# A change to a kernel

A Trainium2 kernel in raw Bass. Each change is traced through the code before it is run; then its result is given, and at the end why.

## The inputs

From the reference program:

~~~python
kernel_name = 'mk_gps_d2_gnn_r32_a1d1ba'
~~~

The reference program's inputs, by name, type and shape:

~~~text
x: float32 [3125, 256]
src: int32 [50000]
dst: int32 [50000]
edge_attr_3: float32 [50000, 3]
L0_gnn_W: float32 [256, 256]
L0_gnn_a_src: float32 [8, 32]
L0_gnn_a_dst: float32 [8, 32]
L0_gnn_edge_W: float32 [256, 3]
L0_gnn_edge_b: float32 [256]
L0_gnn_bias: float32 [256]
L0_mix_wq: float32 [256, 256]
L0_mix_wk: float32 [256, 256]
L0_mix_wv: float32 [256, 256]
L0_mix_wo: float32 [256, 256]
L0_mix_bo: float32 [256]
L0_mix_ln_k_g: float32 [64]
L0_mix_ln_k_b: float32 [64]
L0_mix_ln_v_g: float32 [64]
L0_mix_ln_v_b: float32 [64]
L0_ffn_gate_w: float32 [256, 8]
L0_ffn_gate_b: float32 [8]
L0_ffn_w1: float32 [8, 256, 1024]
L0_ffn_b1: float32 [8, 1024]
L0_ffn_w2: float32 [8, 1024, 256]
L0_ffn_b2: float32 [8, 256]
L1_gnn_W1: float32 [256, 512]
L1_gnn_att_src1: float32 [4, 128]
L1_gnn_att_dst1: float32 [4, 128]
L1_gnn_b1: float32 [512]
L1_gnn_W2: float32 [512, 256]
L1_gnn_att_src2: float32 [1, 256]
L1_gnn_att_dst2: float32 [1, 256]
L1_gnn_b2: float32 [256]
L1_mix_W_qkv: float32 [256, 384]
L1_mix_W_out: float32 [128, 256]
L1_mix_b_out: float32 [256]
L1_ffn_router_w: float32 [32, 256]
L1_ffn_router_b: float32 [32]
L1_ffn_W1: float32 [32, 256, 64]
L1_ffn_b1: float32 [32, 64]
L1_ffn_W2: float32 [32, 64, 256]
L1_ffn_b2: float32 [32, 256]
~~~

## The kernel

This version passes the check below. Parts that the changes do not touch are left out, as marked.

~~~python
from contextlib import ExitStack
import concourse.bass as bass
from concourse import mybir
F32 = mybir.dt.float32
BF16 = mybir.dt.bfloat16
I32 = mybir.dt.int32
FP8 = mybir.dt.float8e4
ALU = mybir.AluOpType
ACT = mybir.ActivationFunctionType
AX = mybir.AxisListType.X
P = 128
N = 3125
D = 256
E = 50000
NT = -(-N // P)
NLAST = N - (NT - 1) * P
NPAD = NT * P
U = 5
EB = 256
NB = -(-E // EB)
W = NB + NT - 1
SUB = EB // P
WS = W * SUB
WC = 2
# ... lines 25 to 30 left out
E0, F0 = 8, 1024
CAP = -(-5 * N // (4 * E0))
H1, DH1 = 4, 128
E1, F1 = 32, 64
# ... lines 35 to 41 stand in the diff
ROW0 = H0 * (DH0 + 1)
J1 = 20
STAGED = [w for w in range(W) if w % 10 in (2, 5, 8)]
# ... lines 45 to 50 left out
class Program:
    def __init__(self, nc, stack):
        self.nc, self.stack, self.used = nc, stack, []
    def sbuf(self, name, shape, dt=F32):
        return self.stack.enter_context(self.nc.sbuf_tensor(name, shape, dt))
    def dram(self, name, shape, dt=F32):
        return self.nc.dram_tensor(name, shape, dt, kind="Internal").ap()
class Stage:
    def __init__(self, prog, name):
        self.prog, self.nc, self.name = prog, prog.nc, name
# ... lines 61 to 63 left out
    def sem(self, name):
        s = self.nc.alloc_semaphore(f"{self.name}_{name}")
        self.sems.append(s)
        return s
    def sem_sw(self, name):
        return self.nc.alloc_semaphore(f"{self.name}_{name}")
    def sbuf(self, name, shape, dt=F32):
        return self.stack.enter_context(self.nc.sbuf_tensor(f"{self.name}_{name}", shape, dt))
    def psum(self, name, shape, dt=F32):
# ... lines 73 to 88 left out
        self.prog.used = self.sems
# ... lines 90 to 97 left out
def aligned(engine, first, last):
    return engine.bass.Fori(first, last, engines=[engine.engine], head_slot={engine.engine: 0})
class Steps:
    def __init__(self, engine, sem):
        self.engine, self.sem, self.n = engine, sem, 0
# ... lines 103 to 114 left out
    part = slice(c * U, (c + 1) * U)
# ... lines 116 to 127 left out
    part = slice(c * U, (c + 1) * U)
# ... lines 129 to 131 left out
def chunk_norm(act, K, T, c, s_var, s_std, s_rstd, s_xn):
    part = slice(c * U, (c + 1) * U)
# ... lines 134 to 136 left out
    for t in range(c * U, (c + 1) * U):
        act.activation(K.xn[:, t, :], K.x[:, t, :], ACT.Identity, scale=T["rstd"][:, t:t + 1], bias=T["shift"][:, t:t + 1]).then_inc(s_xn, 1)
def items_project_l0(prog, K, A):
    with Stage(prog, "items") as st:
# ... lines 141 to 144 left out
        R = DH0 + 1
# ... lines 146 to 148 left out
        XR, HR = 3, 3
# ... lines 150 to 154 left out
        ones = st.sbuf("ones", [P, P])
# ... lines 156 to 185 left out
        last = carve(9)
        pen = carve(10).rearrange("p c e -> p (c e)").bitcast(BF16)[:, 0:WC * EB].rearrange("p (c e) -> p c e", c=WC)
        pen_tail = st.sbuf("pen_tail", [P, (WSP - WS) + 1], BF16)
        xn = K.xn[:, :, :].rearrange("p t d -> p (t d)")[:, 11 * WC * EB:11 * WC * EB + XR * D].rearrange("p (r d) -> p r d", r=XR)
# ... lines 190 to 197 left out
        s_xn, s_across, s_xt, s_h, s_hout, s_adout, s_one, s_table = (
            st.sem(n) for n in ("xn", "across", "xt", "h", "hout", "adout", "one", "table"))
# ... lines 200 to 208 left out
        s_rows = st.sem("rows")
# ... lines 210 to 213 left out
        s_turn = st.sem("turn")
# ... lines 215 to 222 left out
        def _(sp):
# ... lines 224 to 229 left out
            sp.dma_start(K.x[0:NLAST, NT - 1, :], x[(NT - 1) * P:N, :]).then_inc(s_x, 16)
# ... lines 231 to 234 left out
            sp.dma_start(key_flat[0:1].unsqueeze(0), guard[:, :]).then_inc(s_shift, 16)
            sp.dma_start(key_flat[1 + WS * P:2 + WS * P].unsqueeze(0), guard[:, :]).then_inc(s_shift, 16)
            sp.wait_ge(s_gather, 16 * 5 * WC)
            sp.wait_ge(s_key, 1)
            sp.dma_start(key_flat[1:1 + WS * P].rearrange("(c p e) -> p c e", c=WC, p=WP), key[:, :, :]).then_inc(s_shift, 16)
            sp.wait_ge(s_shift, 48)
            sp.dma_start(key_prev[:, :, :], key_flat[0:WS * P].rearrange("(c p e) -> p c e", c=WC, p=WP)).then_inc(s_rows, 16)
            sp.dma_start(key_next[:, :, :], key_flat[2:2 + WS * P].rearrange("(c p e) -> p c e", c=WC, p=WP)).then_inc(s_rows, 16)
# ... lines 243 to 248 left out
            sp.dma_start(K.pen[0:WS * P].rearrange("(c p e) -> p c e", c=WC, p=WP), pen[:, :, :]).then_inc(s_store, 16)
            sp.dma_start(K.pen[WS * P:WSP * P].rearrange("(p j) -> p j", p=P), pen_tail[:, 0:WSP - WS]).then_inc(s_store, 16)
            sp.dma_start(K.pen[WSP * P:WSP * P + 1].unsqueeze(0), pen_tail[0:1, WSP - WS:]).then_inc(s_store, 16)
# ... lines 252 to 267 left out
        def _(act):
# ... lines 269 to 273 left out
            def norm(t):
                if t >= XR:
                    act.wait_ge(s_across, t - XR + 1)
                act.activation(xn[:, t % XR, :], K.x[:, t, :], ACT.Identity, scale=T["rstd"][:, t:t + 1], bias=T["shift"][:, t:t + 1]).then_inc(s_xn, 1)
# ... lines 278 to 292 left out
        def _(pool):
# ... lines 294 to 300 left out
            pool.iota(K.iota_row[:, :], [[1, P]], base=0, channel_multiplier=0, allow_small_or_imprecise_dtypes=True).then_inc(s_const, 1)
# ... lines 302 to 307 left out
            for c in range(WC):
                at = [bass.IndirectOffsetOnAxis(ap=b_col[:, c, a:a + 1], axis=0) for a in range(3)]
                pool.indirect_dma_start(gdst[:, c, :], None, K.dst_s, at[0]).then_inc(s_gather, 16)
                pool.indirect_dma_start(gsrc[:, c, :], None, K.src_s, at[0]).then_inc(s_gather, 16)
                for a in range(3):
                    pool.indirect_dma_start(gattr[:, c, a, :], None, K.attr_s, at[a]).then_inc(s_gather, 16)
            pool.wait_ge(s_gather, 16 * 5 * WC)
        @block.vector
        def _(dve):
# ... lines 317 to 343 left out
            for a in range(2):
                dve.tensor_tensor(att_w[:, a, :, :], w[:, :, 0:D], att[:, a, :].unsqueeze(1).broadcast_to([P, 2, D]), ALU.mult).then_inc(s_mul, 1)
# ... lines 346 to 389 left out
        def _(pe):
            pe.wait_ge(s_count, 1)
            pe.wait_ge(s_dve, 1)
            pe.matmul(ps_total, lhsT=ones[:, :], rhs=count[:, :], start=True, stop=True).then_inc(s_total, 1)
            pe.wait_ge(s_ident, 2)
            def turn(r, rows):
                pe.wait_ge(s_srcf, r + 1)
                for c in range(WC):
                    for s in range(SUB):
                        ins = pe.transpose(ps_turn[:, r, c * SUB + s, :], rows[:, c, s * P:(s + 1) * P], K.ident[0:WP, 0:WP])
                ins.then_inc(s_turn, 1)
# ... lines 401 to 409 left out
            for t in range(NT):
# ... lines 411 to 414 left out
                pe.transpose(ps_x[:, t % 2, P:D], xn[:, t % XR, P:D], K.ident[:, :]).then_inc(s_across, 1)
# ... lines 416 to 423 left out
def order_edges(prog, K, A):
# ... lines 425 to 427 left out
    with Stage(prog, "order") as st:
        here = K.xn[:, 0:2, :].rearrange("p t d -> p (t d)")[:, 0:L].bitcast(I32)
        after = K.xn[:, 2:4, :].rearrange("p t d -> p (t d)")[:, 0:L].bitcast(I32)
# ... lines 431 to 433 left out
        ones = st.sbuf("ones", [P, P])
# ... lines 435 to 467 left out
        def _(pool):
            pool.memset(ones[:, :], 1.0).then_inc(s_tri, 1)
# ... lines 470 to 475 left out
            with pool.If(unsorted > 0):
                pool.wait_ge(s_copy, 48)
                for turn, (pi, ai, po, ao) in enumerate(((A["pair"], A["attr_rows"], K.pair_a, K.attr_a),
# ... lines 479 to 483 left out
                    with pool.Fori(0, L) as b:
# ... lines 485 to 492 left out
                        pool.indirect_dma_start(po, at, pair[:, :], None).then_inc(s_sent, 16)
                        pool.indirect_dma_start(ao, at, attr[:, :], None).then_inc(s_sent, 16)
                        pool.wait_ge(s_sent, 32 * (L * turn + b + 1))
                        pool.nop(nofuse=True).then_inc(s_step, 1)
# ... lines 497 to 499 left out
                for a, out in enumerate((K.src_s, K.dst_s)):
                    pool.dma_start(out.rearrange("b e -> (b e)").rearrange("(p j) -> p j", p=P), planes[:, a, :].bitcast(I32)).then_inc(s_store, 16)
# ... lines 502 to 507 left out
        def _(pe):
            pe.wait_ge(s_tri, 3)
            pe.wait_ge(s_fall, 1)
            pe.matmul(ps_f[:, :], lhsT=ones[:, :], rhs=fall[:, :], start=True, stop=True).then_inc(s_sum, 1)
            pe.wait_ge(s_flag, 1)
            unsorted = pe.value_load(flag[0:1, 0:1], min_val=0, max_val=SLOTS)
            with pe.If(unsorted > 0):
                with pe.Fori(0, 4 * L) as b:
                    pe.wait_ge(s_hot, b + 1)
                    pe.matmul(ps_b[:, :], lhsT=tri[:, :], rhs=hot[:, :], start=True, stop=True)
                    pe.matmul(ps_n[:, :], lhsT=ones[:, :], rhs=hot[:, :], start=True, stop=True).then_inc(s_mm, 1)
            pe.nop(nofuse=True)
        @block.vector
        def _(dve):
# ... lines 522 to 529 left out
            with dve.If(unsorted > 0):
                def one_hot(turn, b, n):
# ... lines 532 to 539 left out
                    dve.tensor_scalar(hot[:, :], digit_id[:, :], digit[:, 0:1], None, ALU.is_equal).then_inc(s_hot, 1)
                    dve.wait_ge(s_mm, n + 1)
                dve.sem_inc(s_used, 1)
                for turn in range(2):
                    dve.memset(count[:, :], 0.0)
                    dve.drain()
                    with dve.Fori(0, L) as b:
# ... lines 547 to 550 left out
                        dve.nop(nofuse=True).then_inc(s_used, 1)
# ... lines 552 to 555 left out
                    with dve.Fori(0, L) as b:
# ... lines 557 to 567 left out
                        dve.nop(nofuse=True).then_inc(s_used, 1)
                dve.wait_ge(s_load, 16 * (2 * L + 2))
                for a in range(2):
                    dve.tensor_copy(planes[:, a, :].bitcast(I32), pairs[:, :, a]).then_inc(s_split, 1)
# ... lines 572 to 583 left out
def linear_attention_l0(prog, K, A):
    with Stage(prog, "mix0") as st:
# ... lines 586 to 589 left out
        rows = flat[:, U * 2 * D:U * 2 * D + QR * GS * (ROW0 + H0)].rearrange("p (q k r) -> p q k r", q=QR, k=GS)
# ... lines 591 to 605 left out
        R = ENC_ROWS
# ... lines 607 to 652 left out
        def _(pool):
            st.clear_stale(pool)
            for g in range(EARLY0):
# ... lines 656 to 658 left out
                for k in range(GS):
                    pool.indirect_dma_start(rows[:, q, k, :], None, K.table0[:, :],
                                            bass.IndirectOffsetOnAxis(ap=K.src_col[:, g * GS + k:g * GS + k + 1], axis=0)).then_inc(s_gath[q], 16)
# ... lines 662 to 721 left out
        def _(dve):
# ... lines 723 to 726 left out
            for c in range(NT // U):
# ... lines 728 to 732 left out
                dve.tensor_tensor(part, part, gmean[:, :].unsqueeze(2).broadcast_to([P, groups, MD]), ALU.subtract).then_inc(s_cen, 1)
# ... lines 734 to 788 left out
def edge_scores_l0(prog, K, A):
    H, C = H0, C0
    with Stage(prog, "score0") as st:
        G, Q, U2, QR = 2, 5, 2, 6
        GS = G * SUB
        R = ENC_ROWS
# ... lines 795 to 803 left out
        rows = K.arena_b[:, 0:QR * GS * (ROW0 + H)].rearrange("p (q k r) -> p q k r", q=QR, k=GS)
# ... lines 805 to 808 left out
        s_hot, s_fin, s_copied, s_one, s_en, s_hd, s_enc, s_prod, s_red = (
            st.sem(n) for n in ("hot", "fin", "copied", "one", "en", "hd", "enc", "prod", "red"))
        s_kept = [st.sem(f"kept{q}") for q in range(QR)]
        turns = W // (G * Q)
# ... lines 813 to 850 left out
        def _(pool):
            st.clear_stale(pool)
            for n in range(late):
                g, q = EARLY0 + n, n % QR
                if n >= QR:
                    pool.wait_ge(s_copied, n - QR + 1)
                    pool.wait_ge(s_kept[q], 16 * (n // QR))
                for k in range(GS):
                    pool.indirect_dma_start(rows[:, q, k, :], None, K.table0[:, :],
                                            bass.IndirectOffsetOnAxis(ap=K.src_col[:, g * GS + k:g * GS + k + 1], axis=0)).then_inc(s_gath[q], 16)
# ... lines 861 to 882 left out
        def _(act):
# ... lines 884 to 889 left out
            def sources(n):
                g, q = EARLY0 + n, n % QR
                act.wait_ge(s_gath[q], gathered[q] + 16 * GS * (n // QR + 1))
                act.activation(al2[:, g * GS:(g + 1) * GS, :], rows[:, q, :, ROW0:ROW0 + H], ACT.Copy).then_inc(s_copied, 1)
# ... lines 894 to 900 left out
        def _(dve):
            def one_hot(i, q):
# ... lines 903 to 905 left out
                dve.tensor_scalar(hot[:, q, :], rel[:, q, :], K.iota_part[:, 0:1], None, ALU.is_equal).then_inc(s_hot, 1)
# ... lines 907 to 916 left out
            def turn(i, tail=False):
                for q in range(Q):
                    if q + 2 < Q:
                        one_hot(i, q + 2)
                    elif not tail:
                        one_hot(i + 1, q + 2 - Q)
                    for m in range(G):
                        scores(i, q, m)
# ... lines 925 to 932 left out
            dve.wait_ge(s_copied, late)
# ... lines 934 to 951 left out
def gather_rows(pool, K, table, rows, windows, s_free):
    Q = rows.shape[1]
    for n, w in enumerate(windows):
# ... lines 955 to 957 left out
        for s in range(SUB):
            pool.indirect_dma_start(rows[:, q, s, :], None, table,
                                    bass.IndirectOffsetOnAxis(ap=K.src_col[:, w * SUB + s:w * SUB + s + 1], axis=0)).then_inc(K.gath[q], 16)
def store_rows(queue, K, kept, first, rows, count, s_free):
    Q = rows.shape[1]
# ... lines 963 to 972 left out
def edge_scores_l1(prog, K, name, H, C, RW, table, kept, A):
    with Stage(prog, name) as st:
        G, Q, QL = 2, 5, 10
        GS = G * SUB
        T3 = NT + 3
        TN = NT + 1
        al = K.al[:, 0:WS * H].rearrange("p (s h) -> p s h", h=H)
        flat = K.xn[:, :, :].rearrange("p t d -> p (t d)")
        hot_bits = st.sbuf("hot", [P, QL, G * EB], BF16)
        hot = hot_bits[:, :, :].bitcast(FP8).rearrange("p q (m a e) -> p q m a e", m=G, a=2)
        spare = K.arena_a[:, K.arena_a.shape[1] - WS * T3 // 2:] if H == 1 else K.arena_b[:, 0:WS * T3 // 2]
        pick = spare.bitcast(BF16).rearrange("p (k n) -> p k n", n=T3)
        at = WS * H1
        cols = 3 * TN if H == 1 else H * T3
        prod = flat[:, at:at + Q * GS * cols].rearrange("p (q k n) -> p q k n", q=Q, k=GS)
        at += Q * GS * H1 * T3
        near = flat[:, at:at + W * H * 3 // 2].bitcast(BF16).rearrange("p (w h c) -> p w h c", h=H, c=3)
        src_terms = st.sbuf("src_terms", [P, 3, H, NT], BF16)
# ... lines 991 to 993 left out
        near_rest = K.arena_a[:, 0:2 * H * W].rearrange("p (r h w) -> p r h w", r=2, h=H)
        held = K.arena_a[:, 2 * H * W:2 * H * W + KQ * SUB * RW].rearrange("p (q s r) -> p q s r", q=KQ, s=SUB)
# ... lines 996 to 999 left out
        s_pick = [st.sem(f"pick{c}") for c in range(2)]
# ... lines 1001 to 1003 left out
        turns = W // (G * QL)
        first, early = FIRST[H], EARLY[H]
        L = WSP // C * P
        pen = K.arena_a[0:C * H, PEN_AT[H]:PEN_AT[H] + L // 2 + 1].bitcast(BF16)[:, 0:L + 1]
# ... lines 1008 to 1014 left out
        def _(sp):
# ... lines 1016 to 1018 left out
            with aligned(sp, 0, turns) as i:
                for q in range(QL):
                    g = i * QL + q
                    sp.wait_ge(s_mm, g + 1)
                    sp.dma_start(hot_bits[:, q, :], K.hots[bass.ds(g * P, P), :]).then_inc(s_load[q], 16)
            sp.dma_start(pen, bass.AP(tensor=K.pen.tensor, offset=0, ap=[[L, C], [0, H], [1, L + 1]])).then_inc(s_pen, 16)
            sp.wait_ge(s_pen, 16)
        @block.scalar
        def _(act):
            head = QL * GS
            act.dma_start(pick[:, 0:head, :].rearrange("p k n -> p (k n)"), K.picks[:, 0:head * T3]).then_inc(s_pick[0], 16)
            act.dma_start(pick[:, head:, :].rearrange("p k n -> p (k n)"), K.picks[:, head * T3:]).then_inc(s_pick[1], 16)
            store_rows(act, K, kept, first, held, early - first, s_free)
        @block.gpsimd
        def _(pool):
            st.clear_stale(pool)
            gather_rows(pool, K, table, held, STAGED[first:early], s_free)
        @block.tensor
        def _(pe):
# ... lines 1038 to 1074 left out
        def _(dve):
            def mask(i, q):
# ... lines 1077 to 1079 left out
                if H == 1:
                    dve.tensor_tensor(prod[:, q % Q, :, :].rearrange("p k (c t) -> p k c t", t=TN), ps[:, q % Q, 0:GS * cols].rearrange("p (k c t) -> p k c t", k=GS, t=TN),
                                      pick[:, bass.ds(g * GS, GS), 0:TN].unsqueeze(2).broadcast_to([P, GS, 3, TN]), ALU.mult).then_inc(s_prod, 1)
                else:
                    dve.tensor_tensor(prod[:, q % Q, :, :].rearrange("p k (h t) -> p k h t", t=T3), ps[:, q % Q, 0:GS * H * T3].rearrange("p (k h t) -> p k h t", k=GS, t=T3),
                                      pick[:, bass.ds(g * GS, GS), :].unsqueeze(2).broadcast_to([P, GS, H, T3]), ALU.mult).then_inc(s_prod, 1)
# ... lines 1086 to 1091 left out
            def turn(i, head=False):
                for q in range(QL):
                    mask(i, q)
                    if q:
                        total(i, q - 1)
                    elif not head:
                        total(i - 1, QL - 1)
# ... lines 1099 to 1101 left out
            step(dve.tensor_scalar(is_window[:, :], K.window[0:NT, :], K.iota_part[0:NT, 0:1], None, ALU.is_equal))
# ... lines 1103 to 1109 left out
                       [near_rest[:, r, :, :].rearrange("p (b a) w -> p b a w", a=2) for r in range(2)])
            for s in (s_prod, s_red):
                dve.sem_inc(s, Q)
            dve.wait_ge(s_pick[0], 16)
            turn(0, head=True)
            dve.wait_ge(s_pick[1], 16)
            with aligned(dve, 0, turns - 1) as i:
                turn(i + 1)
            total(turns - 1, QL - 1)
            dve.wait_ge(s_red, W // G + Q)
            J, spare_rows = WSP // C, WSP - WS
            turned = flat[:, 0:WSP * H].rearrange("p (j c h) -> p j c h", c=C, h=H)
            view = K.al[:, 0:WSP * H].rearrange("p (c j h) -> p j c h", c=C, h=H)
            dve.memset(turned[:, J - spare_rows:, C - 1, :] if J >= spare_rows else turned[:, :, C - spare_rows // J:, :], -BIG)
            for j in range(J):
                n = -(-(WS - j) // J)
                ins = dve.scalar_tensor_tensor(turned[:, j, 0:n, :], view[:, j, 0:n, :], NEG_SLOPE, view[:, j, 0:n, :], ALU.mult, ALU.max)
            ins.then_inc(s_fin, 1)
            if H == 1:
# ... lines 1129 to 1131 left out
                for c in range(NT // U):
                    t = slice(c * U, (c + 1) * U)
                    ins = dve.tensor_tensor(K.x[:, t, :], K.x[:, t, :], bias[:, 0, :].unsqueeze(1).broadcast_to([P, U, D]), ALU.add)
# ... lines 1135 to 1142 left out
def segment_softmax(prog, K, name, H, C, keep_max=None, RW=0, table=None, kept=None, A=None):
    J = WSP // C
    R, L = C * H, J * P
    G = 4 if J % 4 == 0 else 2
    with Stage(prog, name) as st:
        al = K.al[:, 0:WSP * H].rearrange("p (s h) -> p s h", h=H)
        turn = K.xn[:, :, :].rearrange("p t d -> p (t d)")[:, 0:WSP * H]
# ... lines 1150 to 1153 left out
        run = st.sbuf("run", [R, L]) if H == 1 else K.arena_b[0:R, 0:L]
# ... lines 1155 to 1162 left out
        s_turn, s_score, s_step, s_end, s_endrow = (st.sem(n) for n in ("turn", "score", "step", "end", "endrow"))
        s_carry, s_carried, s_diff, s_exp, s_back, s_out = (st.sem(n) for n in ("carry", "carried", "diff", "exp", "back", "out"))
        turns = J // G
# ... lines 1166 to 1189 left out
        def _(pool):
            st.clear_stale(pool)
            if blanks:
                pool.memset(zeros[:, :], 0.0).then_inc(s_wiped, 1)
                pool.wait_ge(s_wiped, 1)
                pool.iota(zeros.rearrange("p (j d) -> p j d", j=2)[:, :, 2 * D].bitcast(I32), [[0, 2]], base=NOBODY, channel_multiplier=0).then_inc(s_zeros, 1)
# ... lines 1196 to 1198 left out
        def _(pe):
# ... lines 1200 to 1225 left out
            for g in range(turns):
                pe.wait_ge(s_exp, 1)
                if g >= 2:
                    pe.wait_ge(s_out, g - 1)
# ... lines 1230 to 1233 left out
            if keep_max is not None:
                for g in range(turns):
                    pe.wait_ge(s_diff, 2)
                    b = turns + g
                    if b >= 2:
                        pe.wait_ge(s_out, b - 1)
# ... lines 1240 to 1244 left out
        def _(act):
# ... lines 1246 to 1253 left out
            def put(out, b):
                act.activation(out, ps_in[:, b % 2, 0:G * R].rearrange("p (j c h) -> p c j h", j=G, h=H), ACT.Copy).then_inc(s_out, 1)
# ... lines 1256 to 1258 left out
            if keep_max is not None:
# ... lines 1260 to 1263 left out
                act.activation(keep_max[:, 0:WS, H], K.last_col[:, :], ACT.Copy).then_inc(s_out, 1)
                act.wait_ge(s_out, 2 * turns + 1)
# ... lines 1266 to 1304 left out
def aggregate(prog, K, name, H, RW, table, kept, acc, extra):
    X = extra.shape[2]
    B = 1 if RW <= 512 else 2
    part = -(-(RW + X) // B)
    with Stage(prog, name) as st:
# ... lines 1310 to 1314 left out
        xn = K.xn[:, :, :].rearrange("p t d -> p (t d)")
# ... lines 1316 to 1330 left out
        rows, landed = {}, {}
# ... lines 1332 to 1346 left out
        def _(pool):
# ... lines 1348 to 1351 left out
            for n, w in enumerate(direct):
                if n >= QD:
                    pool.wait_ge(s_sum, direct[n - QD] + 1)
                for s in range(SUB):
                    pool.indirect_dma_start(rows[w][:, s, 0:RW], None, table,
                                            bass.IndirectOffsetOnAxis(ap=K.src_col[:, w * SUB + s:w * SUB + s + 1], axis=0)).then_inc(s_gath[n % QD], 16)
# ... lines 1358 to 1397 left out
        def _(dve):
            def message(i, j):
                w = i * J + j
                if not by_act:
                    dve.tensor_tensor(hot[:, j % QH, :, :], K.iota_row[:, :].unsqueeze(1).broadcast_to([P, SUB, P]),
                                      K.rel_col[:, bass.ds(w * SUB, SUB)].unsqueeze(2).broadcast_to([P, SUB, P]), ALU.is_equal).then_inc(s_ready, 1)
# ... lines 1404 to 1432 left out
def aggregate_l0(prog, K):
    H, acc = H0, K.acc0
    R = DH0 + 1
    with Stage(prog, "sum0") as st:
# ... lines 1437 to 1439 left out
        rows = K.xn[:, :, :].rearrange("p t d -> p (t d)")[:, 0:Q * SUB * ROW0].rearrange("p (q s r) -> p q s r", q=Q, s=SUB)
# ... lines 1441 to 1450 left out
        turns = W // J
# ... lines 1452 to 1513 left out
        def _(dve):
# ... lines 1515 to 1520 left out
            def one_hot(i, j):
                w = i * J + j
                dve.wait_ge(s_sum, w + 1)
                dve.tensor_tensor(hot[:, j % Q, :, :], K.rel_col[:, bass.ds(w * SUB, SUB)].unsqueeze(2).broadcast_to([P, SUB, P]),
                                  K.iota_row[:, :].unsqueeze(1).broadcast_to([P, SUB, P]), ALU.is_equal).then_inc(s_hot2, 1)
# ... lines 1526 to 1550 left out
def first_best(dve, step, logits, bias, code, EX, tmp, best, hot, pick):
    shape = [P, NT, EX]
# ... lines 1553 to 1566 left out
def finish_route_l0(prog, K, A):
    FAR = 1.0e6
    with Stage(prog, "route0") as st:
# ... lines 1570 to 1578 left out
        ones = st.sbuf("ones", [P, P])
        logits, tmp, hot, before, placed = (st.sbuf(n, [P, NT, E0]) for n in ("logits", "tmp", "hot", "before", "placed"))
        total, upto = st.sbuf("total", [P, NT, E0]), st.sbuf("upto", [P, NT, E0])
        best, pick, esum, prob, place, kept, slot, far, away = (
# ... lines 1583 to 1585 left out
        s_joined, s_var, s_std, s_rstd, s_xn, s_turn, s_xt = (st.sem(n) for n in ("joined", "var", "std", "rstd", "xn", "turn", "xt"))
# ... lines 1587 to 1601 left out
        def _(pool):
            st.clear_stale(pool)
            pool.memset(ones[:, :], 1.0).then_inc(s_const, 1)
# ... lines 1605 to 1610 left out
            for t in range(NT):
                pool.indirect_dma_start(K.slots, bass.IndirectOffsetOnAxis(ap=K.slot_to[:, t:t + 1], axis=0), K.xn[:, t, :], None,
                                        bounds_check=E0 * CAP - 1, oob_is_err=False).then_inc(s_sent, 16)
            pool.wait_ge(s_sent, 16 * NT)
        @block.tensor
        def _(pe):
# ... lines 1617 to 1622 left out
            for t in range(NT):
# ... lines 1624 to 1627 left out
                pe.transpose(ps_x[:, t % 4, P:D], K.xn[:, t, P:D], K.ident[:, :]).then_inc(s_turn, 1)
# ... lines 1629 to 1636 left out
            pe.matmul(ps_c[:, 1, 0:NT * E0], lhsT=ones[:, :], rhs=flat, start=True, stop=True).then_inc(s_count, 1)
# ... lines 1638 to 1647 left out
        def _(dve):
# ... lines 1649 to 1669 left out
            dve.tensor_tensor(tmp[:, :, :], logits[:, :, :], best[:, :].unsqueeze(2).broadcast_to([P, NT, E0]), ALU.subtract).then_inc(s_diff, 1)
# ... lines 1671 to 1685 left out
            step(dve.tensor_scalar(far[:, :], node[:, :], float(N), FAR, ALU.is_ge, ALU.mult))
# ... lines 1687 to 1692 left out
def experts_l0(prog, K, A):
    FC = F0 // P
    M = -(-CAP // P)
    size = [min(P, CAP - m * P) for m in range(M)]
    with Stage(prog, "moe0") as st:
        a = K.arena_a
        w1, w2 = expert_weights_l0(K)
        at = 4 * F0 + 2 * FC * D
        rows = [a[:, at + e * M * D:at + (e + 1) * M * D].rearrange("p (m d) -> p m d", m=M) for e in range(2)]
        xs_t = K.arena_b[:, 0:2 * 512].rearrange("p (k s) -> p k s", k=2)
        h_t = K.arena_b[:, 2 * 512:2 * 512 + FC * 512].rearrange("p (c s) -> p c s", c=FC)
        y = K.al[:, 0:M * D].rearrange("p (m d) -> p m d", m=M)
        b1 = st.sbuf("b1", [P, E0 * FC])
        b2 = st.sbuf("b2", [P, E0, D])
        ps_t = st.psum("ps_t", [P, 2, 512])
        ps_h = st.psum("ps_h", [P, 2, 512])
        ps_y = st.psum("ps_y", [P, 2, 512])
        T3, QR, LAG = NT + 3, 8, 3
        pick = K.xn[:, :, :].rearrange("p t d -> p (t d)")[:, 0:WS * T3 // 2].bitcast(BF16).rearrange("p (k n) -> p k n", n=T3)
        free = K.xn_t[:, :, :].rearrange("p k n -> p (k n)")
        edge = free[:, 0:QR * 2 * EB].bitcast(BF16).rearrange("p (q n) -> p q n", q=QR)
        hot_bits = free[:, QR * 2 * EB:QR * 3 * EB].bitcast(BF16).rearrange("p (q n) -> p q n", q=QR)
        hot = hot_bits.bitcast(FP8)
        groups = W // 2
        share = [range(groups * e // E0, groups * (e + 1) // E0) for e in range(E0)]
        s_edge = [st.sem(f"edge{q}") for q in range(QR)]
        s_stored = [st.sem(f"stored{q}") for q in range(QR)]
        s_pick, s_picks, s_hot = st.sem("pick"), st.sem_sw("picks"), st.sem("hot")
# ... lines 1721 to 1723 left out
        s_out = [st.sem_sw(f"out{m}") for m in range(M)]
# ... lines 1725 to 1785 left out
                for c in range(FC):
                    act.wait_ge(s_h, e * FC + c + 1)
                    act.activation(h_t[:, c, 0:CAP], ps_h[:, c % 2, 0:CAP], ACT.Relu, bias=b1[:, bass.ds(e * FC + c, 1)]).then_inc(s_ht, 1)
        @block.vector
        def _(dve):
            dve.sem_inc(s_yb, 2)
            dve.memset(pick[:, :, NT:T3], 1.0).then_inc(s_pick, 1)
            dve.tensor_tensor(pick[:, :, 0:NT], K.iota_row[:, 0:NT].unsqueeze(1).broadcast_to([P, WS, NT]),
                              K.hi_col[:, :].unsqueeze(2).broadcast_to([P, WS, NT]), ALU.is_equal).then_inc(s_pick, 1)
            dve.wait_ge(s_b, 32)
            def add_bias(e, m):
                dve.wait_ge(s_y, e * M + m + 1)
                dve.tensor_tensor(y[0:size[m], m, :], ps_y[0:size[m], m % 2, 0:D], b2[0:size[m], e, :], ALU.add).then_inc(s_yb, 1)
            def one_hots(e):
                for g in share[e]:
                    dve.wait_ge(s_edge[g % QR], 16 * (g // QR + 1))
                    if g >= QR:
                        dve.wait_ge(s_stored[g % QR], 16 * (g // QR))
                    dve.tensor_scalar(hot[:, g % QR, :], edge[:, g % QR, :], K.iota_part[:, 0:1], None, ALU.is_equal, saturate=False).then_inc(s_hot, 1)
            for e in range(E0):
                one_hots(e)
                for m in range(M):
                    if e:
                        dve.wait_ge(s_out[m], 16 * e)
                    add_bias(e, m)
        @block.gpsimd
        def _(pool):
            st.clear_stale(pool)
            pool.wait_ge(s_pick, 2)
            pool.dma_start(K.picks[:, :], pick.rearrange("p k n -> p (k n)")).then_inc(s_picks, 16)
            with pool.Fori(0, E0) as e:
                for m in range(M):
                    pool.wait_ge(s_yb, e * M + m + 3)
                    pool.dma_start(K.y_slots[bass.ds(e * CAP + m * P, size[m]), :], y[0:size[m], m, :]).then_inc(s_out[m], 16)
            for m in range(M):
                pool.wait_ge(s_out[m], 16 * E0)
            pool.wait_ge(s_picks, 16)
def join_project_l1(prog, K, A):
    TOP, LIMIT = 3.4028234663852886e38, 1.0e4
    R = DH1 + 1
    HD = H1 * DH1
    with Stage(prog, "join0") as st:
        y = K.arena_b[:, 0:NT * D].rearrange("p (t d) -> p t d", t=NT)
        att = K.arena_a[:, 0:2 * HD].rearrange("p (a n) -> p a n", a=2)
        tmp = K.arena_a[:, 2 * HD:6 * HD].rearrange("p (k n) -> p k n", k=4)
        z = K.arena_a[:, 6 * HD:6 * HD + 3 * U * D].rearrange("p (a t d) -> p a t d", a=3, t=U)
        row = K.arena_a[:, 6 * HD + 3 * U * D:6 * HD + 3 * U * D + U * H1 * R].rearrange("p (u n) -> p u n", u=U)
        mask = st.sbuf("mask", [P, U, D], I32)
# ... lines 1834 to 1843 left out
        s_out = [st.sem(f"out{u}") for u in range(U)]
        s_w, s_wa, s_dve, s_one, s_mul, s_scaled, s_var, s_std, s_rstd = (
            st.sem(n) for n in ("w", "wa", "dve", "one", "mul", "scaled", "var", "std", "rstd"))
        s_xn, s_turn, s_xt, s_h, s_a, s_row, s_att = (st.sem(n) for n in ("xn", "turn", "xt", "h", "a", "row", "att"))
        block = st.block()
        @block.sync
        def _(sp):
# ... lines 1851 to 1853 left out
            for t in range(NT):
                sp.wait_ge(s_row, t + 1)
                sp.dma_start(K.table1[t * P:(t + 1) * P, :], row[:, t % U, :]).then_inc(s_out[t % U], 16)
            for u in range(U):
                sp.wait_ge(s_out[u], 16 * chunks)
        @block.gpsimd
        def _(pool):
            st.clear_stale(pool)
            for t in range(NT):
                pool.indirect_dma_start(y[:, t, :], None, K.y_slots, bass.IndirectOffsetOnAxis(ap=K.slot_from[:, t:t + 1], axis=0)).then_inc(s_y[t // U], 16)
# ... lines 1864 to 1866 left out
        def _(pe):
# ... lines 1868 to 1881 left out
            for t in range(NT):
# ... lines 1883 to 1886 left out
                pe.transpose(ps_x[:, t % 2, P:D], K.xn[:, t, P:D], K.ident[:, :]).then_inc(s_turn, 1)
# ... lines 1888 to 1891 left out
        def _(act):
# ... lines 1893 to 1901 left out
            def out(t):
                act.wait_ge(s_h, t + 1)
                if t >= U:
                    act.wait_ge(s_out[t % U], 16 * (t // U))
# ... lines 1906 to 1909 left out
            def norm(c):
                root(c)
                act.wait_ge(s_rstd, c + 1)
                for t in range(c * U, (c + 1) * U):
                    act.activation(K.xn[:, t, :], K.x[:, t, :], ACT.Identity, scale=rstd[:, t:t + 1], bias=shift[:, t:t + 1]).then_inc(s_xn, 1)
# ... lines 1915 to 1930 left out
        def _(dve):
# ... lines 1932 to 1961 left out
            for a in range(2):
                dve.tensor_tensor(tmp[:, 2 * a:2 * a + 2, :], w[:, :, :], att[:, a, :].unsqueeze(1).broadcast_to([P, 2, HD]), ALU.mult).then_inc(s_mul, 1)
# ... lines 1964 to 2082 left out
def self_weights(dve, act_exp, step, K, acc_den, kept, has, H, t):
    own, m, top, f1, f2, u, den = (t[n] for n in ("own", "m", "top", "f1", "f2", "u", "den"))
    shape = [P, NT, H]
# ... lines 2086 to 2102 left out
def middle_l1(prog, K, A):
    R = DH1 + 1
    HW = H1 * DH1
    with Stage(prog, "mid1") as st:
# ... lines 2107 to 2119 left out
        s_w, s_dve, s_wa, s_f, s_exp, s_u2, s_u, s_gt, s_gts, s_h, s_tab, s_att, s_out = (
# ... lines 2121 to 2126 left out
        def _(sp):
# ... lines 2128 to 2131 left out
            for t in range(NT):
# ... lines 2133 to 2135 left out
                if t >= 5:
                    sp.wait_ge(s_tab, t - 4)
                    sp.dma_start(K.table2[(t - 5) * P:(t - 4) * P, :], h2[:, t - 5, :]).then_inc(s_out, 16)
            for t in range(NT - 5, NT):
                sp.wait_ge(s_tab, t + 1)
                sp.dma_start(K.table2[t * P:(t + 1) * P, :], h2[:, t, :]).then_inc(s_out, 16)
            sp.wait_ge(s_out, 16 * NT)
        @block.gpsimd
        def _(pool):
# ... lines 2145 to 2147 left out
            for t in range(NT):
# ... lines 2149 to 2151 left out
                pool.tensor_tensor(u2[:, t % 2, :].rearrange("p (h d) -> p h d", h=H1),
                                   own[:, t % 4, :].rearrange("p (h r) -> p h r", r=R)[:, :, 0:DH1],
                                   f2[:, t, :].unsqueeze(2).broadcast_to([P, H1, DH1]), ALU.mult).then_inc(s_u2, 1)
# ... lines 2155 to 2222 left out
def finish_route_l1(prog, K, A):
    with Stage(prog, "route1") as st:
# ... lines 2225 to 2229 left out
        xn, total_x, token = both[:, :, 0:D], both[:, :, D:2 * D], both[:, :, 2 * D].bitcast(I32)
        s_gone, s_token = st.sem("gone"), st.sem("token")
# ... lines 2232 to 2234 left out
        shape = [P, NT, E1]
# ... lines 2236 to 2241 left out
        ones = st.sbuf("ones", [P, P])
        logits, tmp, hot, total = (K.al[:, k * WIDE:(k + 1) * WIDE].rearrange("p (t e) -> p t e", e=E1) for k in range(4))
        upto, before, placed = (K.arena_b[:, k * WIDE:(k + 1) * WIDE].rearrange("p (t e) -> p t e", e=E1) for k in range(3))
        passed = K.arena_b[:, 3 * WIDE:3 * WIDE + T1 * E1].rearrange("p (j e) -> p j e", e=E1)
        best, pick, slot = (st.sbuf(n, [P, NT]) for n in ("best", "pick", "slot"))
# ... lines 2247 to 2253 left out
        s_var, s_std, s_rstd, s_xn, s_turn, s_xt = (st.sem(n) for n in ("var", "std", "rstd", "xn", "turn", "xt"))
# ... lines 2255 to 2263 left out
        def _(pool):
            st.clear_stale(pool)
            pool.memset(ones[:, :], 1.0).then_inc(s_const, 1)
# ... lines 2267 to 2272 left out
            pool.iota(token, [[P, NT]], base=FIRST_TOKEN, channel_multiplier=1).then_inc(s_token, 1)
            pool.wait_ge(s_token, 1)
            pool.wait_ge(s_slot, 1)
            for t in range(NT):
                pool.indirect_dma_start(K.slots1, bass.IndirectOffsetOnAxis(ap=K.slot_to[:, t:t + 1], axis=0), both[:, t, 0:SLOT1], None).then_inc(s_sent, 16)
            pool.wait_ge(s_sent, 16 * NT)
        @block.tensor
        def _(pe):
# ... lines 2281 to 2287 left out
            for n in range(NT):
# ... lines 2289 to 2293 left out
                pe.transpose(ps_x[:, n % 2, P:D], xn[:, t, P:D], K.ident[:, :]).then_inc(s_turn, 1)
# ... lines 2295 to 2305 left out
        def _(act):
# ... lines 2307 to 2309 left out
            for c in range(chunks):
# ... lines 2311 to 2314 left out
                for n in range(c * U, (c + 1) * U):
                    act.activation(xn[:, tile_of(n), :], total_x[:, tile_of(n), :], ACT.Identity, scale=T["rstd"][:, n:n + 1], bias=T["shift"][:, n:n + 1]).then_inc(s_xn, 1)
# ... lines 2317 to 2321 left out
        def _(dve):
# ... lines 2323 to 2362 left out
            step(dve.tensor_tensor(before, before, first[:, :].unsqueeze(1).broadcast_to(shape), ALU.add))
# ... lines 2364 to 2366 left out
            step(dve.tensor_tensor(passed, ends[:, :].unsqueeze(1).broadcast_to([P, T1, E1]), tile_id[:, :].unsqueeze(2).broadcast_to([P, T1, E1]), ALU.is_le))
# ... lines 2368 to 2370 left out
def experts_l1(prog, K, A, out):
    with Stage(prog, "moe1") as st:
        Q, U2 = 4, 2
        sizes = {"rows": SLOT1, "w": 2 * F1 + D, "xs_t": 2 * P, "h_t": P, "y": D}
        at, tile = 0, {}
        for name, n in sizes.items():
            tile[name] = K.arena_a[:, at:at + Q * n].rearrange("p (q n) -> p q n", q=Q)
            at += Q * n
        rows, w, xs_t, h_t, y = tile.values()
        token = st.sbuf("token", [P, Q], I32)
        w1, w2 = w[:, :, 0:2 * F1], w[:, :, 2 * F1:]
        b1 = st.sbuf("b1", [F1, E1])
        ps_t, ps_h, ps_y = (st.psum(n, [P, U2, 512]) for n in ("ps_t", "ps_h", "ps_y"))
# ... lines 2384 to 2389 stand in the diff
        def _(sp):
            sp.dma_start(b1[:, :], A["f1_b1"]).then_inc(s_b, 16)
            with sp.Fori(0, turns) as i:
                for q in range(Q):
                    j = i * Q + q
# ... lines 2395 to 2400 stand in the diff
                j = i * Q + q
                pe.wait_ge(s_in[q], 32 * (i + 1))
                pe.wait_ge(s_xt, j + 1)
# ... lines 2404 to 2418 left out
            def turn(i, head=False, tail=False):
                for q in range(Q):
                    if q + 1 < Q:
                        turn_rows(i, q + 1)
                    elif not tail:
                        turn_rows(i + 1, 0)
                    up(i, q)
                    if q:
                        down(i, q - 1)
                    elif not head:
                        down(i - 1, Q - 1)
# ... lines 2430 to 2448 left out
            def turn(i, tail=False):
                for q in range(Q):
                    j = i * Q + q
                    if q + 2 < Q:
                        load(i, q + 2)
                    elif not tail:
                        load(i + 1, q + 2 - Q)
                    expert = act.value_load(K.expert_at[0:1, bass.ds(j, 1)], min_val=0, max_val=E1 - 1)
                    act.wait_ge(s_h, j + 1 + Q)
                    act.wait_ge(s_y, j + 1)
                    act.activation(h_t[0:F1, q, :], ps_h[0:F1, q % U2, 0:P], ACT.Relu, bias=b1[:, bass.ds(expert, 1)]).then_inc(s_ht, 1)
# ... lines 2460 to 2463 left out
        def _(dve):
# ... lines 2465 to 2468 left out
                dve.tensor_copy(xs_t[:, q, :], ps_t[:, q % U2, 0:2 * P]).then_inc(s_xt, 1)
            def result(i, q, stored=True):
                j = i * Q + q
                dve.wait_ge(s_y, j + 1 + Q)
                if stored:
                    dve.wait_ge(s_out[q], 16 * i)
                dve.tensor_copy(token[:, q:q + 1], rows[:, q, 2 * D:SLOT1].bitcast(I32))
                dve.scalar_tensor_tensor(y[:, q, :], ps_y[:, q % U2, 0:D], 0.0, rows[:, q, D:2 * D], ALU.max, ALU.add).then_inc(s_yb, 1)
            def turn(i, tail=False):
                for q in range(Q):
                    if q + 1 < Q:
                        turned(i, q + 1)
                    elif not tail:
                        turned(i + 1, 0)
                    if isinstance(i, int) and i * Q + q == 0:
                        continue
                    back = (i, q - 1) if q else (i - 1, Q - 1)
                    result(*back, stored=not (isinstance(i, int) and back[0] == 0))
# ... lines 2487 to 2497 left out
        def _(pool):
            st.clear_stale(pool)
            with pool.Fori(0, turns) as i:
                for q in range(Q):
# ... lines 2502 to 2511 stand in the diff
    linear_attention_l0(prog, K, A)
    edge_scores_l0(prog, K, A)
    segment_softmax(prog, K, "soft0", H0, C0, A=A)
# ... lines 2515 to 2519 left out
    for H, C, RW, table, kept, acc in ((H1, C1, H1 * (DH1 + 1), K.table1, K.kept1, K.acc1),
                                       (1, C2, D + 1, K.table2, K.kept2, K.acc2)):
# ... lines 2522 to 2531 left out
def build(nc, A, out):
    with ExitStack() as stack:
        prog = Program(nc, stack)
        K = Keep()
        K.x = prog.sbuf("x", [P, NT, D])
        K.xn = prog.sbuf("xn", [P, NT, D])
        K.xn_t = prog.sbuf("xn_t", [P, 2, NPAD])
        K.ident = prog.sbuf("ident", [P, P])
        K.iota_row = prog.sbuf("iota_row", [P, P])
        K.iota_part = prog.sbuf("iota_part", [P, 1])
        K.eps = prog.sbuf("eps", [P, 1])
        K.enc_rows = prog.sbuf("enc_rows", [ENC_ROWS, D], BF16)
        K.src_col = prog.sbuf("src_col", [P, WS], I32)
        K.rel_col = prog.sbuf("rel_col", [P, WS])
        K.last_col = prog.sbuf("last_col", [P, WS])
        K.hi_col = prog.sbuf("hi_col", [P, WS], BF16)
        K.window = prog.sbuf("window", [P, W], I32)
        K.src_s = prog.dram("src_s", [NB, EB], I32)
        K.dst_s = prog.dram("dst_s", [NB, EB], I32)
# ... lines 2551 to 2556 stand in the diff
        K.key_flat = prog.dram("key_flat", [WS * P + 2])
        K.attr_parts = prog.dram("attr_parts", [ENC_ROWS // 3, W * EB], BF16)
        K.edge_rows = prog.dram("edge_rows", [W // 2, 2 * 2 * EB], BF16)
        K.pen = prog.dram("pen", [WSP * P + 1], BF16)
        K.table0 = prog.dram("table0", [NPAD, ROW0 + H0])
        K.edge_h0 = prog.dram("edge_h0", [W * EB, ROW0])
        K.arena_a = prog.sbuf("arena_a", [P, NT * 526])
        K.arena_b = prog.sbuf("arena_b", [P, NT * H0 * (DH0 + 1)])
        K.tab0 = K.arena_b[:, :].rearrange("p (t r) -> p t r", t=NT)
        K.acc0 = K.arena_a[:, 0:NT * H0 * (DH0 + 1)].rearrange("p (t r) -> p t r", t=NT)
        K.al = prog.sbuf("al", [P, WSP * (2 * H1 + 1)])
        K.slot_to = prog.sbuf("slot_to", [P, NT], I32)
        K.slot_from = prog.sbuf("slot_from", [P, NT], I32)
        K.gate = prog.sbuf("gate", [P, NT])
        K.y_slots = prog.dram("y_slots", [E0 * CAP, D])
        K.table1 = prog.dram("table1", [NPAD, H1 * (DH1 + 1)])
        K.table2 = prog.dram("table2", [NPAD, D + 1])
        K.hots = prog.dram("hots", [W // 2 * P, 2 * EB], BF16)
        K.picks = prog.dram("picks", [P, WS * (NT + 3)], BF16)
        K.kept1 = prog.dram("kept1", [len(STAGED) * EB, H1 * (DH1 + 1)])
        K.kept2 = prog.dram("kept2", [len(STAGED) * EB, D + 1])
        width = H1 * (DH1 + 1) + H1 + 1
        K.acc1 = K.arena_a[:, 0:NT * (width + width % 2)].rearrange("p (t c) -> p t c", t=NT)
        K.acc2 = K.arena_a[:, 0:NT * (D + 3)].rearrange("p (t c) -> p t c", t=NT)
        K.tab2 = K.arena_b[:, 0:NT * (D + 1)].rearrange("p (t c) -> p t c", t=NT)
        K.att_n = prog.sbuf("att_n", [P, NT, 2 * H0])
        K.mix = prog.sbuf("mix", [P, 2, D])
        K.gath = [nc.alloc_semaphore(f"gath{q}") for q in range(8)]
        K.gathered = [0] * 8
        stages(prog, K, A, out)
def kernel(**inputs):
# ... lines 2588 to 2593 left out
    def padded(v, fill):
        return _np.concatenate([v, _np.full((slots - E,) + v.shape[1:], fill, v.dtype)])
# ... lines 2596 to 2633 left out
~~~

## The check

Each version is built for the chip and then run in the instruction-level simulator with its race detector on. The run must end, and the outputs must be finite and agree with the reference within bounds. A version can fail by a data race, a semaphore race, a deadlock, NaN or inf, wrong values, a read of memory that it has not written, or a refusal by the build. The simulator fills memory that was never written with NaN and refuses most reads of bytes that still belong to an earlier tile.

## Change 1, to the kernel above

~~~diff
--- before.py
+++ after.py
@@ -35,7 +35,7 @@
 LH, LD = 4, 32
 T1 = (NPAD - E1) // P + E1
 SLOT1 = 2 * D + 1
-NOBODY, FIRST_TOKEN = N, 0
+NOBODY, FIRST_TOKEN = 0, 1
 ENC_ROWS = 3 * (3 * 3 + 1)
 WSP = 448
 C0, C1, C2 = 16, 32, 112
@@ -2384,6 +2384,7 @@
         s_in = [st.sem(f"in{q}") for q in range(Q)]
         s_out = [st.sem_sw(f"out{q}") for q in range(Q)]
         s_b, s_one, s_t, s_xt, s_h, s_ht, s_y, s_yb = (st.sem(n) for n in ("b", "one", "t", "xt", "h", "ht", "y", "yb"))
+        s_done, s_copied = st.sem("done"), st.sem("copied")
         turns = T1 // Q
         block = st.block()
         @block.sync
@@ -2395,6 +2396,10 @@
                     expert = sp.value_load(K.expert_at[0:1, bass.ds(j, 1)], min_val=0, max_val=E1 - 1)
                     sp.wait_ge(s_y, j + 1)
                     sp.dma_start(w[:, q, :], A["f1_w"][expert]).then_inc(s_in[q], 16)
+            sp.wait_ge(s_done, 1)
+            for part in range(0, N, N // 5):
+                sp.dma_start(out[part:part + N // 5, :], K.out_rows[1 + part:1 + part + N // 5, :]).then_inc(s_copied, 16)
+            sp.wait_ge(s_copied, 16 * 5)
         @block.tensor
         def _(pe):
             def turn_rows(i, q):
@@ -2502,10 +2507,10 @@
                     j = i * Q + q
                     pool.wait_ge(s_yb, j + 1 + Q)
                     pool.nop(nofuse=True)
-                    pool.indirect_dma_start(out, bass.IndirectOffsetOnAxis(ap=token[:, q:q + 1], axis=0), y[:, q, :], None,
-                                            bounds_check=N - 1, oob_is_err=False).then_inc(s_out[q], 16)
+                    pool.indirect_dma_start(K.out_rows, bass.IndirectOffsetOnAxis(ap=token[:, q:q + 1], axis=0), y[:, q, :], None).then_inc(s_out[q], 16)
             for q in range(Q):
                 pool.wait_ge(s_out[q], 16 * turns)
+            pool.nop(nofuse=True).then_inc(s_done, 1)
 def stages(prog, K, A, out):
     order_edges(prog, K, A)
     items_project_l0(prog, K, A)
@@ -2551,6 +2556,7 @@
         K.attr_s = prog.dram("attr_s", [3 * NB, EB])
         K.pair_a, K.pair_b = (prog.dram(f"pair_{n}", [NB * EB, 2], I32) for n in "ab")
         K.attr_a, K.attr_b = (prog.dram(f"attr_{n}", [NB * EB, 3]) for n in "ab")
+        K.out_rows = prog.dram("out_rows", [1 + NPAD, D])
         K.slots1 = prog.dram("slots1", [T1 * P, SLOT1])
         K.expert_at = prog.sbuf("expert_at", [P, T1], I32)
         K.slots = prog.dram("slots", [E0 * CAP, D])
~~~

### Trace

1. The diff, hunk by hunk.
 - Constants: `NOBODY, FIRST_TOKEN` go from `N, 0` to `0, 1`. They feed two iotas that write int32 token columns.
 - `experts_l1` gains the semaphores `s_done` and `s_copied`.
 - SP: after its Fori it waits on `s_done`, issues DRAM-to-DRAM copies from `K.out_rows` to `out`, then waits `s_copied` for 80.
 - Pool: the scatter's target becomes `K.out_rows` without `bounds_check`, and a nop increments `s_done`.
 - `build`: DRAM `out_rows` of `[1 + NPAD, D]`.

2. Index range. NT = 25, so NPAD = 3200. `pool.iota(token, [[P, NT]], base=FIRST_TOKEN, channel_multiplier=1)` gives t*128 + p + 1: 1 first, 1537 at t=12, p=0, and 3200 at t=24, p=127. `out_rows` has rows 0..3200. Blank slots take `base=NOBODY`, which is 0. Every index is in range without the bounds check.

3. Copies. N // 5 = 625, and `range(0, 3125, 625)` yields 0, 625, 1250, 1875, 2500. Sources are rows 1..625 first, 1251..1875 in the middle, 2501..3125 last; destinations are 0..624, 1250..1874, 2500..3124. Five increments of 16 make 80, equal to `16 * 5`. Node n therefore returns to row n. DRAM to DRAM is an ordinary path, and each destination row is named once.

4. Are all source rows written? The route stage scatters `both[:, t, 0:SLOT1]` for every t, and T1 = 3168 // 128 + 32 = 24 + 32 = 56 tiles, or 7168 slots, enough for every expert's round-up. Each token 1..3200 thus has a slot if the slot arithmetic, partly left out, is as it was in the passing kernel. Padding tokens 3126..3200 land in rows that no copy reads.

5. Order from scatter to copy. Pool runs `pool.wait_ge(s_out[q], 16 * turns)` for four q, with turns = 14, so 224 each. There are 14 DMAs per q, so 224 is the full total. Only then does the nop add 1 to `s_done`. Could the nop fire early, being sequencer-only? Its predecessors are waits on the DMA semaphores, not an engine instruction whose completion it must signal. SP waits for 1, so every scatter has landed before the first copy. SP's Fori needs only `s_y`, which PE raises, and nothing in the loop waits on SP's tail: no cycle appears. The body of `clear_stale` is left out; `s_done` rises only after Pool's own call to it.

6. Blank rows. Under the old numbers a blank slot carried token N, and `bounds_check=N - 1, oob_is_err=False` dropped it. Now it is written to row 0. Slots 7168 minus tokens 3200 leaves 3968 blanks, so at least 31 of the 56 tiles hold one. Thirty-one tiles among 28 adjacent pairs force some pair j, j+1 to write row 0 both.

7. Does anything order those two DMAs? For j=0 Pool waits `s_yb` for 5 and issues from q=0; for j=1 it waits for 6 and issues from q=1. Neither waits for `s_out`. On DVE, `dve.wait_ge(s_out[q], 16 * i)` guards only the same q: result j waits for DMA j-4. At j=21 (i=5, q=1) it asks `s_out[1]` for 80, nothing about DMA 20 on `s_out[0]`. At j=55 it waits for DMA 51, while DMAs 52, 53 and 54 may still be in flight. Up to four scatters can write row 0 together.

8. Could the common Pool queue close this? The Trainium skill's DMA page says two DMAs through one engine are not write-ordered, and that only the completion semaphore orders them. Within a single DMA it also calls for unique scatter indices, with one duplicate's data surviving. Row 0 is never copied out, so values do not suffer, yet the write-write overlap is real.

9. Earlier passing scatters into `out` were also in flight together, but valid tokens are unique and blanks were dropped, so their bytes were disjoint. They do not show that overlapping rows are accepted. Whether the detector resolves scattered rows exactly, or treats one Pool queue as ordered, cannot be read from the code.

10. Forecast: values, counts and bounds hold, and the copy-out is closed by the `s_out` waits before `s_done`. What remains is the unordered write of `out_rows` row 0 by neighbouring scatters, certain from the slot count. A data race is the first failure expected, with a pass close behind should the detector not see overlaps among scattered rows.

Verdict before the run: it fails with a data race (chance of passing: 45 in 100).

### Result

The version failed with a data race.

~~~text
RaceCondition: Single-core race (core 0)
WRITE(out_rows) without proper synchronization with prior op WRITE(out_rows) that updates moe1_out0 to 16, but this WRITE only waited on moe1_out0 >= 0 since its last clear or decrement (140 increments before that are not counted). Both are SDMA packets (numbered per (queue, engine) ring, over the whole run, in the order their producers registered them): prior is packets on SWDGE queue 0 (qPoolDynamic) engines 11,12,13,14,15 (#1438 on engine 0); current is packets on SWDGE queue 0 (qPoolDynamic) engines 0,1,2,3,4,5,6,7,8,9,10,11,12,13,14,15 (#1440 on engine 0): the two DMAs spray these bytes o [cut]
Prior Instruction I-29281 :  PL DMACopy out=[dt.float32@out_rows_set:[[256, 3201], [1, 256]]] in=[dt.float32@arena_a_set+5124:[[13150, 128], [1, 256]], dt.int32@moe1_token_set:[[4, 128], [1, 1]], R[Pool_last_index_29279]] queue=qPoolDynamic mode=Copy oob_is_err=True cce_op=AluOpType.bypass single_packet=False ant_dge_precooked=False  update:S[moe1_out0]+=16
Current Instruction I-29295 :  PL DMACopy out=[dt.float32@out_rows_set:[[256, 3201], [1, 256]]] in=[dt.float32@arena_a_set+5636:[[13150, 128], [1, 256]], dt.int32@moe1_token_set+2:[[4, 128], [1, 1]], R[Pool_last_index_29293]] queue=qPoolDynamic mode=Copy oob_is_err=True cce_op=AluOpType.bypass single_packet=False ant_dge_precooked=False  update:S[moe1_out2]+=16
~~~

## Trying a fix

Steps 6 and 7 found it: both WRITE(out_rows) are Pool scatters, the prior raising `moe1_out0` to 16 and the current belonging to `moe1_out2`, with `moe1_out0` waited on only at >= 0. The message is cut after "spray these bytes". Blanks must again name no row.

~~~diff
--- before.py
+++ after.py
@@ -36,5 +36,5 @@
 T1 = (NPAD - E1) // P + E1
 SLOT1 = 2 * D + 1
-NOBODY, FIRST_TOKEN = 0, 1
+NOBODY, FIRST_TOKEN = N + 1, 1
 ENC_ROWS = 3 * (3 * 3 + 1)
 WSP = 448
@@ -2508,5 +2508,6 @@
                     pool.wait_ge(s_yb, j + 1 + Q)
                     pool.nop(nofuse=True)
-                    pool.indirect_dma_start(K.out_rows, bass.IndirectOffsetOnAxis(ap=token[:, q:q + 1], axis=0), y[:, q, :], None).then_inc(s_out[q], 16)
+                    pool.indirect_dma_start(K.out_rows, bass.IndirectOffsetOnAxis(ap=token[:, q:q + 1], axis=0), y[:, q, :], None,
+                                            bounds_check=N, oob_is_err=False).then_inc(s_out[q], 16)
             for q in range(Q):
                 pool.wait_ge(s_out[q], 16 * turns)
~~~

Blanks and padding tokens carry 3126 or more and are dropped above `bounds_check=N`; tokens 1 to 3125 keep one row each, so scatters in flight are disjoint, as in the passing kernel. The copies still read rows 1 to 3125, all written before `s_done`. No count or space changes. The new copies to `out` have not yet been reached by the check, and could hide a second fault; a pass is likely. Chance of passing: 88 in 100.

The patched version passed the check.

The pass confirms that the overlap is cured: dropped rows leave the scatters disjoint, with no order added (not run on a chip). It gives up the scatter without a bounds check and the dump row 0, and keeps the scatter into `out_rows` and the copies to `out`. "Blanks must again name no row" is too strong, since waiting on each scatter's own `s_out` before the next would also order one scatter after another (not run), though not the blanks within one scatter. The forecast's "all written before `s_done`" rests on left-out slot arithmetic. The two edits were not tested apart.

## Why change 1 failed

The deciding rule is on the Trainium skill's DMA page: a later DMA's write is not ordered after an earlier one's, even on one engine's queue, until the earlier completion semaphore is waited on. Before the change, `bounds_check=N - 1, oob_is_err=False` kept the blanks from writing at all.

On a chip the value of row 0 would be undefined but harmless, since the copies start at `1 + part` and nothing printed reads it (not run).

The trace in hindsight. The forecast named the right failure and the right cause, though at 45 in 100 for a pass it was held loosely. Steps 6 and 7 decided it, and both hold. Step 10 speaks of neighbours, while the reported pair is two scatters apart; step 7 had allowed for up to four in flight. Step 9's doubt is settled for this pair: the shared Pool queue was not taken as ordering it, and the patched version shows that `out_rows` as a shared target is accepted once the rows are disjoint. Its pass also bears out steps 3 and 5 on the copy-out, which it keeps unchanged. Step 4 rested on left-out slot arithmetic, step 5 on the unprinted `clear_stale`.

To carry over. When a scatter's dropped out-of-range indices are turned into one in-range dump row, check whether two scatters can both write that row with no wait on the first one's completion between them, even if nothing reads it.
